# Recurrent-layer activations broadcast straight from SBUF to SBUF, without the DRAM round trip, with W1/W2 re-laid to match

A Trainium2 kernel in raw Bass, reviewed for correctness before it was run.

## The reference

~~~python
import numpy as np
import jax
import jax.numpy as jnp
def _softmax(x, axis=-1):
    return jax.nn.softmax(x, axis=axis)
def _gelu(x):
    return jax.nn.gelu(x, approximate=True)
def _silu(x):
    return jax.nn.silu(x)
def _sigmoid(x):
    return jax.nn.sigmoid(x)
def _layernorm(x, axis=-1, eps=1e-05):
    m = jnp.mean(x, axis=axis, keepdims=True)
    v = jnp.var(x, axis=axis, keepdims=True)
    return (x - m) / jnp.sqrt(v + eps)
def _scatter_add(tgt, idx, src, axis=0):
    return tgt.at[idx].add(src)
def _segment_sum(src, seg, n):
    return jax.ops.segment_sum(src, seg, n)
kernel_name = 'mk_dlrm_tower_d1_rec_r8_b2b877'
def setup_inputs(seed: int=0):
    np.random.seed(seed)
    _w = jnp.asarray
    def _rec_inputs():
        import jax
        import jax.numpy as jnp
        _tk = jax.random.key(seed)
        dense_ctx = jax.random.normal(jax.random.fold_in(_tk, 190), (512, 16), jnp.float32)
        ids = jnp.stack([jax.random.randint(jax.random.fold_in(_tk, 200 + f), (512,), 0, v, jnp.int32) for f, v in enumerate([125000, 1250, 125000, 125000, 1250, 12500, 1250, 1000, 12500, 125000, 1000, 125000, 12500, 1000, 1000, 1000, 1250, 12500, 125000, 1250, 125000, 1000, 1250, 1000, 1250, 1250, 1250, 1250, 12500, 1000, 1250, 1000])], axis=1)
        tbl_0 = 0.05 * jax.random.normal(jax.random.fold_in(_tk, 500 + 0), (125000, 16), jnp.float32)
        tbl_1 = 0.05 * jax.random.normal(jax.random.fold_in(_tk, 500 + 1), (1250, 16), jnp.float32)
        tbl_2 = 0.05 * jax.random.normal(jax.random.fold_in(_tk, 500 + 2), (125000, 16), jnp.float32)
        tbl_3 = 0.05 * jax.random.normal(jax.random.fold_in(_tk, 500 + 3), (125000, 16), jnp.float32)
        tbl_4 = 0.05 * jax.random.normal(jax.random.fold_in(_tk, 500 + 4), (1250, 16), jnp.float32)
        tbl_5 = 0.05 * jax.random.normal(jax.random.fold_in(_tk, 500 + 5), (12500, 16), jnp.float32)
        tbl_6 = 0.05 * jax.random.normal(jax.random.fold_in(_tk, 500 + 6), (1250, 16), jnp.float32)
        tbl_7 = 0.05 * jax.random.normal(jax.random.fold_in(_tk, 500 + 7), (1000, 16), jnp.float32)
        tbl_8 = 0.05 * jax.random.normal(jax.random.fold_in(_tk, 500 + 8), (12500, 16), jnp.float32)
        tbl_9 = 0.05 * jax.random.normal(jax.random.fold_in(_tk, 500 + 9), (125000, 16), jnp.float32)
        tbl_10 = 0.05 * jax.random.normal(jax.random.fold_in(_tk, 500 + 10), (1000, 16), jnp.float32)
        tbl_11 = 0.05 * jax.random.normal(jax.random.fold_in(_tk, 500 + 11), (125000, 16), jnp.float32)
        tbl_12 = 0.05 * jax.random.normal(jax.random.fold_in(_tk, 500 + 12), (12500, 16), jnp.float32)
        tbl_13 = 0.05 * jax.random.normal(jax.random.fold_in(_tk, 500 + 13), (1000, 16), jnp.float32)
        tbl_14 = 0.05 * jax.random.normal(jax.random.fold_in(_tk, 500 + 14), (1000, 16), jnp.float32)
        tbl_15 = 0.05 * jax.random.normal(jax.random.fold_in(_tk, 500 + 15), (1000, 16), jnp.float32)
        tbl_16 = 0.05 * jax.random.normal(jax.random.fold_in(_tk, 500 + 16), (1250, 16), jnp.float32)
        tbl_17 = 0.05 * jax.random.normal(jax.random.fold_in(_tk, 500 + 17), (12500, 16), jnp.float32)
        tbl_18 = 0.05 * jax.random.normal(jax.random.fold_in(_tk, 500 + 18), (125000, 16), jnp.float32)
        tbl_19 = 0.05 * jax.random.normal(jax.random.fold_in(_tk, 500 + 19), (1250, 16), jnp.float32)
        tbl_20 = 0.05 * jax.random.normal(jax.random.fold_in(_tk, 500 + 20), (125000, 16), jnp.float32)
        tbl_21 = 0.05 * jax.random.normal(jax.random.fold_in(_tk, 500 + 21), (1000, 16), jnp.float32)
        tbl_22 = 0.05 * jax.random.normal(jax.random.fold_in(_tk, 500 + 22), (1250, 16), jnp.float32)
        tbl_23 = 0.05 * jax.random.normal(jax.random.fold_in(_tk, 500 + 23), (1000, 16), jnp.float32)
        tbl_24 = 0.05 * jax.random.normal(jax.random.fold_in(_tk, 500 + 24), (1250, 16), jnp.float32)
        tbl_25 = 0.05 * jax.random.normal(jax.random.fold_in(_tk, 500 + 25), (1250, 16), jnp.float32)
        tbl_26 = 0.05 * jax.random.normal(jax.random.fold_in(_tk, 500 + 26), (1250, 16), jnp.float32)
        tbl_27 = 0.05 * jax.random.normal(jax.random.fold_in(_tk, 500 + 27), (1250, 16), jnp.float32)
        tbl_28 = 0.05 * jax.random.normal(jax.random.fold_in(_tk, 500 + 28), (12500, 16), jnp.float32)
        tbl_29 = 0.05 * jax.random.normal(jax.random.fold_in(_tk, 500 + 29), (1000, 16), jnp.float32)
        tbl_30 = 0.05 * jax.random.normal(jax.random.fold_in(_tk, 500 + 30), (1250, 16), jnp.float32)
        tbl_31 = 0.05 * jax.random.normal(jax.random.fold_in(_tk, 500 + 31), (1000, 16), jnp.float32)
        _rk = jax.random.fold_in(_tk, 7)
        W_top1 = 0.0693375 * jax.random.normal(jax.random.fold_in(_tk, 801), (208, 512), jnp.float32)
        W_top2 = 0.0441942 * jax.random.normal(jax.random.fold_in(_tk, 802), (512, 256), jnp.float32)
        W_top3 = 0.0625 * jax.random.normal(jax.random.fold_in(_tk, 803), (256, 1), jnp.float32)
        b_top1 = jnp.zeros((512,), jnp.float32)
        b_top2 = jnp.zeros((256,), jnp.float32)
        return (dense_ctx, ids, tbl_0, tbl_1, tbl_2, tbl_3, tbl_4, tbl_5, tbl_6, tbl_7, tbl_8, tbl_9, tbl_10, tbl_11, tbl_12, tbl_13, tbl_14, tbl_15, tbl_16, tbl_17, tbl_18, tbl_19, tbl_20, tbl_21, tbl_22, tbl_23, tbl_24, tbl_25, tbl_26, tbl_27, tbl_28, tbl_29, tbl_30, tbl_31, W_top1, b_top1, W_top2, b_top2, W_top3)
    dense_ctx, ids, tbl_0, tbl_1, tbl_2, tbl_3, tbl_4, tbl_5, tbl_6, tbl_7, tbl_8, tbl_9, tbl_10, tbl_11, tbl_12, tbl_13, tbl_14, tbl_15, tbl_16, tbl_17, tbl_18, tbl_19, tbl_20, tbl_21, tbl_22, tbl_23, tbl_24, tbl_25, tbl_26, tbl_27, tbl_28, tbl_29, tbl_30, tbl_31, W_top1, b_top1, W_top2, b_top2, W_top3 = _rec_inputs()
    def _L0_rec_setup():
        import jax, jax.numpy as jnp
        import numpy as np
        B, M, D = (2048, 32, 16)
        LAYERS = [64, 64, 64]
        key = jax.random.key(seed)
        ks = jax.random.split(key, 4)
        inp = {'embeddings': jax.random.normal(ks[0], (B, M, D), dtype=jnp.float32)}
        hk_1 = M
        for i, hk in enumerate(LAYERS):
            scale = (2.0 / (M * hk_1 + hk)) ** 0.5
            inp[f'W{i}'] = jax.random.normal(ks[i + 1], (M, hk_1, hk), dtype=jnp.float32) * scale
            hk_1 = hk
        return inp
    _L0_rec_all = _L0_rec_setup()
    _L0_rec_in = {k: v for k, v in _L0_rec_all.items() if k in ('W0', 'W1', 'W2')}
    del _L0_rec_all
    return {'dense_ctx': dense_ctx, 'ids': ids, 'tbl_0': tbl_0, 'tbl_1': tbl_1, 'tbl_2': tbl_2, 'tbl_3': tbl_3, 'tbl_4': tbl_4, 'tbl_5': tbl_5, 'tbl_6': tbl_6, 'tbl_7': tbl_7, 'tbl_8': tbl_8, 'tbl_9': tbl_9, 'tbl_10': tbl_10, 'tbl_11': tbl_11, 'tbl_12': tbl_12, 'tbl_13': tbl_13, 'tbl_14': tbl_14, 'tbl_15': tbl_15, 'tbl_16': tbl_16, 'tbl_17': tbl_17, 'tbl_18': tbl_18, 'tbl_19': tbl_19, 'tbl_20': tbl_20, 'tbl_21': tbl_21, 'tbl_22': tbl_22, 'tbl_23': tbl_23, 'tbl_24': tbl_24, 'tbl_25': tbl_25, 'tbl_26': tbl_26, 'tbl_27': tbl_27, 'tbl_28': tbl_28, 'tbl_29': tbl_29, 'tbl_30': tbl_30, 'tbl_31': tbl_31, 'W_top1': W_top1, 'b_top1': b_top1, 'W_top2': W_top2, 'b_top2': b_top2, 'W_top3': W_top3, 'L0_rec_W0': _L0_rec_in['W0'], 'L0_rec_W1': _L0_rec_in['W1'], 'L0_rec_W2': _L0_rec_in['W2']}
def reference(dense_ctx, ids, tbl_0, tbl_1, tbl_2, tbl_3, tbl_4, tbl_5, tbl_6, tbl_7, tbl_8, tbl_9, tbl_10, tbl_11, tbl_12, tbl_13, tbl_14, tbl_15, tbl_16, tbl_17, tbl_18, tbl_19, tbl_20, tbl_21, tbl_22, tbl_23, tbl_24, tbl_25, tbl_26, tbl_27, tbl_28, tbl_29, tbl_30, tbl_31, W_top1, b_top1, W_top2, b_top2, W_top3, L0_rec_W0, L0_rec_W1, L0_rec_W2):
    import jax
    import jax.numpy as jnp
    def _L0_rec_ref(embeddings, W0, W1, W2):
        import jax, jax.numpy as jnp
        import numpy as np
        B, M, D = (2048, 32, 16)
        LAYERS = [64, 64, 64]
        x0 = embeddings
        xk = x0
        outs = []
        for W in (W0, W1, W2):
            xk = jax.nn.relu(jnp.einsum('bmd,bhd,mhk->bkd', x0, xk, W))
            outs.append(jnp.sum(xk, axis=2))
        return jnp.concatenate(outs, axis=1)
    e = jnp.stack([tbl_0[ids[:, 0]], tbl_1[ids[:, 1]], tbl_2[ids[:, 2]], tbl_3[ids[:, 3]], tbl_4[ids[:, 4]], tbl_5[ids[:, 5]], tbl_6[ids[:, 6]], tbl_7[ids[:, 7]], tbl_8[ids[:, 8]], tbl_9[ids[:, 9]], tbl_10[ids[:, 10]], tbl_11[ids[:, 11]], tbl_12[ids[:, 12]], tbl_13[ids[:, 13]], tbl_14[ids[:, 14]], tbl_15[ids[:, 15]], tbl_16[ids[:, 16]], tbl_17[ids[:, 17]], tbl_18[ids[:, 18]], tbl_19[ids[:, 19]], tbl_20[ids[:, 20]], tbl_21[ids[:, 21]], tbl_22[ids[:, 22]], tbl_23[ids[:, 23]], tbl_24[ids[:, 24]], tbl_25[ids[:, 25]], tbl_26[ids[:, 26]], tbl_27[ids[:, 27]], tbl_28[ids[:, 28]], tbl_29[ids[:, 29]], tbl_30[ids[:, 30]], tbl_31[ids[:, 31]]], axis=1)
    z = _L0_rec_ref(e, L0_rec_W0, L0_rec_W1, L0_rec_W2)
    z = z.reshape(z.shape[0], -1)
    h = jnp.concatenate([z, dense_ctx], axis=1)
    h = jnp.maximum(h @ W_top1 + b_top1, 0.0)
    h = jnp.maximum(h @ W_top2 + b_top2, 0.0)
    y = h @ W_top3
    return y
_drawn_inputs = setup_inputs
def setup_inputs(seed=0):
    import zlib
    import numpy as np
    out = dict(_drawn_inputs(seed))
    spreads = {'b_top1': (0.0, 2.0), 'b_top2': (0.0, 0.8)}
    factors = {'tbl_0': 8.0,
     'tbl_1': 8.0,
     'tbl_2': 8.0,
     'tbl_3': 8.0,
     'tbl_4': 8.0,
     'tbl_5': 8.0,
     'tbl_6': 8.0,
     'tbl_7': 8.0,
     'tbl_8': 8.0,
     'tbl_9': 8.0,
     'tbl_10': 8.0,
     'tbl_11': 8.0,
     'tbl_12': 8.0,
     'tbl_13': 8.0,
     'tbl_14': 8.0,
     'tbl_15': 8.0,
     'tbl_16': 8.0,
     'tbl_17': 8.0,
     'tbl_18': 8.0,
     'tbl_19': 8.0,
     'tbl_20': 8.0,
     'tbl_21': 8.0,
     'tbl_22': 8.0,
     'tbl_23': 8.0,
     'tbl_24': 8.0,
     'tbl_25': 8.0,
     'tbl_26': 8.0,
     'tbl_27': 8.0,
     'tbl_28': 8.0,
     'tbl_29': 8.0,
     'tbl_30': 8.0,
     'tbl_31': 8.0,
     'L0_rec_W0': 3.596,
     'L0_rec_W1': 8.0,
     'L0_rec_W2': 8.0,
     'dense_ctx': 7.472}
    for name, (base, spread) in spreads.items():
        noise = np.random.default_rng([zlib.crc32(name.encode()), seed]).standard_normal(out[name].shape)
        drawn = base * np.exp(spread * noise) if base else spread * noise
        out[name] = jnp.asarray(drawn.astype(out[name].dtype))
    for name, factor in factors.items():
        out[name] = (out[name] * factor).astype(out[name].dtype)
    return out
~~~

## The kernel before

This version passed the check below.

~~~python
from contextlib import ExitStack
import numpy as np
import concourse.bass as bass
from concourse import mybir
F32 = mybir.dt.float32
I32 = mybir.dt.int32
ALU = mybir.AluOpType
ACT = mybir.ActivationFunctionType
AXIS = mybir.AxisListType
B, M, D, K = 512, 32, 16, 64
TB = 32
C = TB * D
NP = B // (2 * TB)
NI, NJ = M // 8, K // 16
JV = NJ - 1
NH = M // 16
CH0 = (3, 2)
MIXED = 16 * 4
G = M // 4
UNITS = 4
RING = 5
SLOTS = 3
H1, H2 = 512, 256
N1, N2 = H1 // 128, H2 // 128
EARLY = NP - 2
LATE = (NP - EARLY) * 2 * TB
COUNT_0 = (0, 0, 1)
def vector_units_before(p):
    return 3 * UNITS * p - 2 * UNITS
def slots_before(p):
    return (2 + 2 * UNITS) * p - 2 * UNITS
def ring_slot(k):
    return k % RING
def starts_before(p):
    return 2 * p - 2
def pool_units_before(p):
    return 2 * UNITS * p - 2 * UNITS
def build(nc, table, ids, base, odd_h16, w0, w0_mirror, w12, dense, w_top1, b_top1, w_top2, b_top2, w_top3, out):
    x0_dram = nc.dram_tensor("x0_rows", (2, 2, M, C), F32).ap()
    x_dram = [nc.dram_tensor(f"x{n + 1}_rows", (2 * K, C), F32).ap() for n in range(2)]
    with ExitStack() as ctx:
        def sb(name, shape, dt=F32):
            return ctx.enter_context(nc.sbuf_tensor(name, shape, dt))
        def sem(name):
            return ctx.enter_context(nc.semaphore(name))
        ids_all = sb("ids_all", [128, NP, 2 * G], I32)
        table_base = sb("table_base", [128, 2 * G], I32)
        row_index = [sb(f"row_index{n}", [128, 2 * G], I32) for n in range(2)]
        gathered_rows = [sb(f"gathered_rows{n}", [128, 2, G, D]) for n in range(2)]
        x0_forms = sb("x0_forms", [128, SLOTS, 2, NI, C])
        h_forms = sb("h_forms", [128, 2, NH + 1, C])
        x0_mixed = sb("x0_mixed", [128, 2, C])
        x_forms = [sb(f"x{n + 1}_forms", [128, 2, NJ, C]) for n in range(2)]
        z_vector = sb("z_vector", [128, RING, JV * 2, C])
        z_pool = sb("z_pool", [128, UNITS, 2, C])
        w0_plain = sb("w0_plain", [128, 5, K])
        w0_extra = sb("w0_extra", [128, 4, K])
        fold_odd = sb("fold_odd", [128, 1])
        w12_sb = sb("w12_sb", [128, 2, NJ, NI, K])
        x_sb = [sb(f"x{n + 1}_sb", [128, C]) for n in range(3)]
        d_sums = sb("d_sums", [128, 3, NP * TB])
        top_in = sb("top_in", [128, 2, 2, NP * TB])
        w_top1_sb = sb("w_top1_sb", [128, 2, H1])
        w_top2_sb = sb("w_top2_sb", [128, N1, H2])
        w_top3_sb = sb("w_top3_sb", [128, N2])
        b_top1_sb = sb("b_top1_sb", [128, N1])
        b_top2_sb = sb("b_top2_sb", [128, N2])
        hidden_at = [0]
        def hidden(blocks, columns):
            at = hidden_at[0]
            hidden_at[0] += blocks * columns
            return h_forms[:].rearrange("p t j c -> p (t j c)")[:, at:at + blocks * columns].rearrange(
                "p (k c) -> p k c", k=blocks)
        hidden1, hidden2 = hidden(N1, EARLY * 2 * TB), hidden(N2, EARLY * 2 * TB)
        late1, late2 = hidden(N1, LATE), hidden(N2, LATE)
        y_sb = x0_mixed[0:1, 0]
        x0_psum = ctx.enter_context(nc.psum_tensor("x0_psum", [128, 2, 2, C], F32))
        result = [ctx.enter_context(nc.psum_tensor(f"result{n}", [128, C], F32)) for n in range(3)]
        y_psum = ctx.enter_context(nc.psum_tensor("y_psum", [128, B], F32))
        early_banks = [result[0], y_psum, result[1]]
        late1_psum = [x0_psum[:, t, 0].rearrange("p (k c) -> p k c", c=LATE) for t in range(2)]
        late2_psum = [x0_psum[:, t, 1] for t in range(2)]
        late3_psum = result[2]
        ids_loaded = sem("ids_loaded")
        w0_loaded = sem("w0_loaded")
        w12_loaded = sem("w12_loaded")
        top_loaded = sem("top_loaded")
        w0_folded = sem("w0_folded")
        index_ready = sem("index_ready")
        gathers_begun = sem("gathers_begun")
        rows_gathered = [[sem(f"rows_gathered_{which}_t{t}") for t in range(2)] for which in ("even", "odd")]
        x0_stored = [sem(f"x0_stored_t{t}") for t in range(2)]
        x0_loaded = [sem(f"x0_loaded_t{t}") for t in range(2)]
        h_loaded = [sem(f"h_loaded_t{t}") for t in range(2)]
        mixed_loaded = [sem(f"mixed_loaded_t{t}") for t in range(2)]
        x_stored = [sem(f"x{n + 1}_stored") for n in range(2)]
        x_loaded = [[sem(f"x{n + 1}_loaded_t{t}") for t in range(2)] for n in range(2)]
        x0_copied = sem("x0_copied")
        z_vector_ready = sem("z_vector_ready")
        z_start_ready = sem("z_start_ready")
        z_vector_used = sem("z_vector_used")
        z_pool_ready = sem("z_pool_ready")
        z_pool_used = sem("z_pool_used")
        x_ready = [sem(f"x{n + 1}_ready") for n in range(3)]
        x_summed = [sem(f"x{n + 1}_summed") for n in range(3)]
        early_in_ready = sem("early_in_ready")
        early_summed = sem("early_summed")
        early_ready = sem("early_ready")
        late_in_ready = sem("late_in_ready")
        late1_summed = sem("late1_summed")
        late2_summed = sem("late2_summed")
        late3_summed = sem("late3_summed")
        late1_by_scalar = sem("late1_by_scalar")
        late1_by_vector = sem("late1_by_vector")
        late2_by_scalar = sem("late2_by_scalar")
        late2_by_vector = sem("late2_by_vector")
        y_ready = sem("y_ready")
        y_stored = sem("y_stored")
        block = ctx.enter_context(nc.Block())
        @block.sync
        def _(sp):
            def store_x0(parity, gathered, loaded_before=None, mixed_before=None, tiles=(0, 1)):
                for t in tiles:
                    if loaded_before is not None:
                        sp.wait_ge(x0_loaded[t], loaded_before)
                        sp.wait_ge(h_loaded[t], loaded_before)
                        sp.wait_ge(mixed_loaded[t], mixed_before)
                    sp.wait_ge(rows_gathered[parity][t], gathered)
                    sp.dma_start(x0_dram[parity, t].rearrange("(g m) (b d) -> (m b) g d", m=4, d=D),
                                 gathered_rows[parity][:, t]).then_inc(x0_stored[t], 16)
            def load_h(parity, t):
                sp.dma_start(h_forms[:, t, 0:NH].rearrange("p j c -> p (j c)"),
                             x0_dram[parity, t].rearrange("(h j) c -> h (j c)", j=NH)
                             .unsqueeze(1).broadcast_to([16, 8, NH * C])).then_inc(h_loaded[t], 16)
            def load_mixed(parity, t):
                rows = x0_dram[parity, t].rearrange("(m q) c -> q m c", q=4)
                for s in range(2):
                    half = slice(64 * s, 64 * s + 64)
                    sp.dma_start(x0_mixed[half, t], rows[2 + s].unsqueeze(1).broadcast_to([8, 8, C])
                                 ).then_inc(mixed_loaded[t], 16)
                    sp.dma_start(h_forms[half, t, NH], rows[2 + s].unsqueeze(0).broadcast_to([8, 8, C])
                                 ).then_inc(mixed_loaded[t], 16)
            def load_x0(parity, t, slot):
                sp.dma_start(x0_forms[:, slot, t].rearrange("p i c -> p (i c)"),
                             x0_dram[parity, t].rearrange("(m i) c -> m (i c)", i=NI)
                             .unsqueeze(0).broadcast_to([16, 8, NI * C])).then_inc(x0_loaded[t], 16)
            def store_x(n, pairs):
                sp.wait_ge(x_ready[n], pairs)
                sp.dma_start(x_dram[n], x_sb[n][:]).then_inc(x_stored[n], 16)
            def load_x(n, pairs_16, forms=None):
                forms = x_forms[n] if forms is None else forms
                sp.wait_ge(x_stored[n], pairs_16)
                for t in range(2):
                    sp.dma_start(forms[:, t].rearrange("p j c -> p (j c)"),
                                 x_dram[n][K * t:K * t + K].rearrange("(h j) c -> h (j c)", j=NJ)
                                 .unsqueeze(1).broadcast_to([16, 8, NJ * C])).then_inc(x_loaded[n][t], 16)
            def x_reread(n, pairs_16):
                for t in range(2):
                    sp.wait_ge(x_loaded[n][t], pairs_16)
            sp.dma_start(ids_all[:], ids).then_inc(ids_loaded, 16)
            gathered = 16 * G
            for t in range(2):
                store_x0(0, gathered, tiles=(t,))
                sp.wait_ge(x0_stored[t], 16)
                load_h(0, t)
                load_x0(0, t, 0)
            for t in range(2):
                load_mixed(0, t)
            store_x0(1, gathered, tiles=(0,))
            sp.wait_ge(x0_copied, 1)
            sp.wait_ge(x0_stored[0], 2 * 16)
            load_x0(1, 0, 1)
            sp.wait_ge(z_vector_ready, 3)
            load_mixed(1, 0)
            store_x0(1, gathered, tiles=(1,))
            sp.wait_ge(z_vector_ready, UNITS)
            load_h(1, 0)
            sp.wait_ge(x0_stored[1], 2 * 16)
            load_h(1, 1)
            load_x0(1, 1, 1)
            store_x(0, 1)
            load_mixed(1, 1)
            load_x(0, 16, x_forms[1])
            store_x0(0, 2 * gathered, loaded_before=16, mixed_before=MIXED)
            x_reread(0, 16)
            store_x(0, 2)
            load_x(0, 2 * 16)
            sp.wait_ge(z_vector_ready, 2 * UNITS)
            for t in range(2):
                sp.wait_ge(x0_stored[t], 3 * 16)
                load_h(0, t)
                load_x0(0, t, 2)
            for t in range(2):
                load_mixed(0, t)
            store_x(1, 1)
            sp.wait_ge(z_vector_ready, 3 * UNITS)
            sp.wait_ge(z_pool_ready, UNITS)
            load_x(1, 16)
            store_x0(1, 2 * gathered, loaded_before=2 * 16, mixed_before=2 * MIXED)
            def step(p, parity, load_next=True, store_second_next=True):
                held = (lambda x: x) if isinstance(p, int) else (lambda x: sp.snap(sp.to_reg(x)))
                slot = held((p + 1) % SLOTS)
                next_parity, mixed_there = 1 - parity, held(MIXED * (p + 1))
                this, next_ = held(p), held(p + 1)
                vector_before, pool_before = held(vector_units_before(p)), held(pool_units_before(p))
                vector_layer_2 = held(vector_units_before(p) + 2 * UNITS)
                pool_layer_2 = held(pool_units_before(p) + UNITS)
                p_16, p1_16, p2_16, last_16 = (held(16 * (p + k)) for k in (0, 1, 2, -1))
                rows_there = held(gathered * ((p - parity) // 2 + 2))
                x_reread(0, p_16)
                store_x(0, next_)
                sp.wait_ge(z_vector_ready, vector_before)
                sp.wait_ge(z_pool_ready, pool_before)
                load_x(0, p1_16)
                x_reread(1, last_16)
                store_x(1, this)
                sp.wait_ge(z_vector_ready, vector_layer_2)
                sp.wait_ge(z_pool_ready, pool_layer_2)
                if load_next:
                    for t in range(2):
                        sp.wait_ge(x0_stored[t], p2_16)
                        load_h(next_parity, t)
                        load_x0(next_parity, t, slot)
                    for t in range(2):
                        load_mixed(next_parity, t)
                load_x(1, p_16)
                if store_second_next:
                    store_x0(parity, rows_there, loaded_before=p1_16, mixed_before=mixed_there)
            with sp.Fori(2, NP - 3, 2) as p:
                step(p, 0)
                step(p + 1, 1)
            step(NP - 2, 0, store_second_next=False)
            step(NP - 1, 1, load_next=False, store_second_next=False)
            x_reread(1, 16 * (NP - 1))
            store_x(1, NP)
            sp.wait_ge(z_vector_ready, vector_units_before(NP) + UNITS)
            sp.wait_ge(z_pool_ready, pool_units_before(NP) + UNITS)
            load_x(1, 16 * NP)
            for k, samples in enumerate((slice(0, EARLY * 2 * TB), slice(EARLY * 2 * TB, B))):
                sp.wait_ge(y_ready, k + 1)
                sp.dma_start(out[samples].rearrange("b o -> o b"), y_sb[:, samples]).then_inc(y_stored, 16)
            sp.wait_ge(y_stored, 32)
        @block.gpsimd
        def _(pool):
            def new_index(p, parity):
                if not (isinstance(p, int) and p < 2):
                    for t in range(2):
                        pool.wait_ge(x0_stored[t], 16 * (p - 1))
                nc.gpsimd.tensor_tensor(row_index[parity][:], ids_all[:, p], table_base[:], ALU.add
                                        ).then_inc(index_ready, 1)
                pool.wait_ge(index_ready, p + 1)
                pool.sem_inc(gathers_begun, 1)
            def gather(t, parity):
                for g in range(G):
                    at = t * G + g
                    nc.gpsimd.indirect_dma_start(
                        gathered_rows[parity][:, t, g], None, table,
                        bass.IndirectOffsetOnAxis(ap=row_index[parity][:, at:at + 1], axis=0)
                    ).then_inc(rows_gathered[parity][t], 16)
            def products(n, p, slot, before, first=False, forms=None):
                forms = x_forms[n] if forms is None else forms
                for u in range(UNITS):
                    half, t = divmod(u, 2)
                    if half == 0:
                        pool.wait_ge(x_loaded[n][t], 16 * (p + 1))
                    if not first:
                        pool.wait_ge(z_pool_used, before + u - UNITS + 1)
                    nc.gpsimd.tensor_tensor(
                        z_pool[:, u],
                        x0_forms[:, slot, t, half::2],
                        forms[:, t, NJ - 1].unsqueeze(1).broadcast_to([128, 2, C]),
                        ALU.mult).then_inc(z_pool_ready, 1)
            pool.wait_ge(ids_loaded, 32)
            for p in range(3):
                new_index(p, p % 2)
                gather(0, p % 2)
                gather(1, p % 2)
            new_index(3, 1)
            gather(0, 1)
            products(0, 0, 0, 0, first=True, forms=x_forms[1])
            products(0, 1, 1, UNITS)
            gather(1, 1)
            def step(p, parity, slot, last_slot, gather_second_next=True):
                products(1, p - 2, last_slot, pool_units_before(p))
                if gather_second_next:
                    new_index(p + 2, parity)
                    gather(0, parity)
                products(0, p, slot, pool_units_before(p) + UNITS)
                if gather_second_next:
                    gather(1, parity)
            with pool.Fori(2, NP - 3, 2) as first:
                for parity in range(2):
                    p = first + parity
                    step(p, parity, pool.snap(p % SLOTS), pool.snap((p - 2) % SLOTS))
            for p in (NP - 2, NP - 1):
                step(p, p % 2, p % SLOTS, (p - 2) % SLOTS, gather_second_next=False)
            for n in range(2):
                products(1, NP - 2 + n, (NP - 2 + n) % SLOTS, pool_units_before(NP) + n * UNITS)
        @block.scalar
        def _(act):
            def relu(n, p, consumed):
                act.wait_ge(z_vector_used if n == 0 else z_pool_used, consumed)
                act.wait_ge(x_summed[n], p + COUNT_0[n])
                if n < 2:
                    act.wait_ge(x_stored[n], 16 * p)
                nc.scalar.activation(x_sb[n][:], result[n][:], ACT.Relu).then_inc(x_ready[n], 1)
            def copies(slot, before, layer_0=None, relus=(), first=False, between={}):
                for u in range(UNITS):
                    half, t = divmod(u, 2)
                    if half == 0 and layer_0 is not None:
                        act.wait_ge(x0_loaded[t], 16 * (layer_0 + 1))
                    if not (first and u < 2):
                        act.wait_ge(z_vector_ready, before + u - 1)
                    if half == 1 and layer_0 is not None:
                        nc.scalar.activation(x0_psum[:, t, 0], x0_forms[:, slot, t, 1], ACT.Copy)
                        act.wait_ge(mixed_loaded[t], MIXED * (layer_0 + 1))
                        nc.scalar.activation(x0_psum[:, t, 1], x0_mixed[:, t], ACT.Copy).then_inc(x0_copied, 1)
                    else:
                        nc.scalar.activation(x0_psum[:, t], x0_forms[:, slot, t, half::2],
                                             ACT.Copy).then_inc(x0_copied, 1)
                    if u == 2:
                        for r in relus:
                            relu(*r)
                    if u in between:
                        between[u]()
            act.dma_start(table_base[:], base).then_inc(ids_loaded, 16)
            act.sem_inc(x_ready[2], COUNT_0[2])
            act.dma_start(w0_plain[:], w0).then_inc(w0_loaded, 16)
            act.dma_start(w0_extra[:], w0_mirror).then_inc(w0_loaded, 16)
            act.dma_start(fold_odd[:], odd_h16).then_inc(w0_loaded, 16)
            act.dma_start(w12_sb[:], w12).then_inc(w12_loaded, 16)
            act.dma_start(w_top1_sb[:, 0], w_top1[0:128]).then_inc(top_loaded, 16)
            act.dma_start(w_top1_sb[0:K + D, 1], w_top1[128:128 + K + D]).then_inc(top_loaded, 16)
            act.dma_start(top_in[K:K + D, 1], dense).then_inc(top_loaded, 16)
            act.dma_start(w_top2_sb[:], w_top2).then_inc(top_loaded, 16)
            act.dma_start(w_top3_sb[:], w_top3).then_inc(top_loaded, 16)
            act.dma_start(b_top1_sb[:], b_top1).then_inc(top_loaded, 16)
            act.dma_start(b_top2_sb[:], b_top2).then_inc(top_loaded, 16)
            copies(0, 0, layer_0=0, first=True)
            relu(0, 0, 2)
            copies(1, UNITS, layer_0=1)
            copies(0, 2 * UNITS, relus=[(0, 1, 4)])
            copies(1, 3 * UNITS, relus=[(1, 0, UNITS)])
            with act.Fori(2, NP, SLOTS) as first:
                for k in range(SLOTS):
                    p, slot = first + k, (2 + k) % SLOTS
                    before, pool_before = vector_units_before(p), pool_units_before(p)
                    copies(slot, before, layer_0=p)
                    copies((slot - 2) % SLOTS, before + UNITS,
                           relus=[(0, p, slots_before(p) + 2), (1, p - 1, pool_before)])
                    copies(slot, before + 2 * UNITS, relus=[(2, p - 2, pool_before + UNITS)])
            def top_block(n, t, pairs, ready):
                nc.scalar.activation(top_in[K * (n % 2):K * (n % 2) + K, n // 2, t, TB * pairs[0]:TB * pairs[1]],
                                     d_sums[K * t:K * t + K, n, TB * pairs[0]:TB * pairs[1]],
                                     ACT.Copy).then_inc(ready, 1)
            def y_out(pairs, bank):
                nc.scalar.activation(
                    y_sb.rearrange("o (p t b) -> o t p b", t=2, b=TB)[:, :, pairs[0]:pairs[1]],
                    bank[0:1, 0:(pairs[1] - pairs[0]) * 2 * TB].rearrange("o (t p b) -> o t p b", t=2, b=TB),
                    ACT.Copy).then_inc(y_ready, 1)
            def early_inputs():
                for n in range(3):
                    act.wait_ge(x_summed[n], EARLY + COUNT_0[n])
                    for t in range(2):
                        top_block(n, t, (0, EARLY), early_in_ready)
            def early(k):
                act.wait_ge(early_summed, k + 1)
                bank = early_banks[k % 3]
                if k < N1:
                    nc.scalar.activation(hidden1[:, k, 0:EARLY * 2 * TB], bank[:, 0:EARLY * 2 * TB], ACT.Relu,
                                         bias=b_top1_sb[:, k:k + 1]).then_inc(early_ready, 1)
                elif k < N1 + N2:
                    nc.scalar.activation(hidden2[:, k - N1, 0:EARLY * 2 * TB], bank[:, 0:EARLY * 2 * TB], ACT.Relu,
                                         bias=b_top2_sb[:, k - N1:k - N1 + 1]).then_inc(early_ready, 1)
                else:
                    y_out((0, EARLY), bank)
            act.wait_ge(top_loaded, 16 * 7)
            before, pool_before = vector_units_before(NP), pool_units_before(NP)
            copies((NP - 2) % SLOTS, before, relus=[(1, NP - 1, pool_before)], between={1: early_inputs})
            copies((NP - 1) % SLOTS, before + UNITS, relus=[(2, NP - 2, pool_before + UNITS)],
                   between={0: lambda: early(0), 1: lambda: early(1)})
            for n in range(2):
                act.wait_ge(x_summed[n], NP)
                for t in range(2):
                    top_block(n, t, (EARLY, NP), late_in_ready)
            for k in range(2, N1 + 1):
                early(k)
            relu(2, NP - 1, pool_before + 2 * UNITS)
            act.wait_ge(x_summed[2], NP + COUNT_0[2])
            top_block(2, 0, (EARLY, NP), late_in_ready)
            early(N1 + 1)
            act.wait_ge(late1_summed, 1)
            for k in range(N1 // 2):
                nc.scalar.activation(late1[:, k], late1_psum[0][:, k], ACT.Relu,
                                     bias=b_top1_sb[:, k:k + 1]).then_inc(late1_by_scalar, 1)
            early(N1 + N2)
            act.wait_ge(late2_summed, 1)
            nc.scalar.activation(late2[:, 0], late2_psum[0][:, 0:LATE], ACT.Relu,
                                 bias=b_top2_sb[:, 0:1]).then_inc(late2_by_scalar, 1)
            act.wait_ge(late3_summed, 1)
            y_out((EARLY, NP), late3_psum)
        @block.vector
        def _(dve):
            def sum_d(n, p):
                dve.wait_ge(x_ready[n], p + 1 + COUNT_0[n])
                nc.vector.tensor_reduce(d_sums[:, n, bass.ds(p * TB, TB)],
                                        x_sb[n][:].rearrange("p (b d) -> p b d", d=D),
                                        AXIS.X, ALU.add).then_inc(x_summed[n], 1)
            def may_multiply(copied, used):
                dve.wait_ge(x0_copied, copied)
                if used is not None:
                    dve.wait_ge(z_vector_used, used)
            def unit(z, left, right, copied, used):
                may_multiply(copied, used)
                nc.vector.tensor_tensor(z, left, right, ALU.mult).then_inc(z_vector_ready, 1)
            def layer_0(p, before, filled, start=0):
                for u in range(UNITS):
                    half, t = divmod(u, 2)
                    z = z_vector[:, ring_slot(start + t)]
                    if half == 0:
                        dve.wait_ge(h_loaded[t], 16 * (p + 1))
                        may_multiply(before + u + 1, must_be_used(filled, t))
                        nc.vector.tensor_tensor(z[:, 2], x0_psum[:, t, 1], h_forms[:, t, 1], ALU.mult)
                        nc.vector.tensor_tensor(z[:, 0:2], x0_psum[:, t, 0].unsqueeze(1).broadcast_to([128, 2, C]),
                                                h_forms[:, t, 0:2], ALU.mult).then_inc(z_vector_ready, 1)
                    else:
                        dve.wait_ge(mixed_loaded[t], MIXED * (p + 1))
                        unit(z[:, 3:5], x0_psum[:, t], h_forms[:, t, 1:3], before + u + 1, None)
            def layer(n, p, before, filled, start, forms=None):
                forms = x_forms[n] if forms is None else forms
                for u in range(UNITS):
                    t = u % 2
                    if u < 2:
                        dve.wait_ge(x_loaded[n][t], 16 * (p + 1))
                    z = z_vector[:, ring_slot(start + u)].rearrange("p (j i) c -> p j i c", i=2)
                    may_multiply(before + u + 1, must_be_used(filled, u))
                    for j, j_end in ((0, 1), (1, JV)) if u == 1 else ((0, JV),):
                        done = nc.vector.tensor_tensor(
                            z[:, j:j_end],
                            x0_psum[:, t].unsqueeze(1).broadcast_to([128, j_end - j, 2, C]),
                            forms[:, t, j:j_end].unsqueeze(2).broadcast_to([128, j_end - j, 2, C]), ALU.mult)
                        done.then_inc(z_vector_ready if j_end == JV else z_start_ready, 1)
            def must_be_used(filled, k):
                if isinstance(filled, int) and filled + k < RING:
                    return None
                return filled + k - RING + 1
            dve.sem_inc(x_summed[2], COUNT_0[2])
            dve.wait_ge(w0_loaded, 48)
            nc.vector.tensor_tensor(w0_plain[:, 1:3], w0_plain[:, 1:3], w0_extra[:, 1:3], ALU.add
                                    ).then_inc(w0_folded, 1)
            for c in (0, 3):
                nc.vector.scalar_tensor_tensor(w0_plain[:, c], w0_extra[:, c], fold_odd[:, 0:1], w0_plain[:, c],
                                               ALU.mult, ALU.add).then_inc(w0_folded, 1)
            layer_0(0, 0, 0, -12)
            layer_0(1, UNITS, 2, -10)
            sum_d(0, 0)
            layer(0, 0, 2 * UNITS, 4, -8, forms=x_forms[1])
            sum_d(0, 1)
            layer(0, 1, 3 * UNITS, 8, -4)
            sum_d(1, 0)
            with dve.Fori(2, NP) as p:
                before, filled = vector_units_before(p), slots_before(p)
                layer_0(p, before, filled)
                layer(1, p - 2, before + UNITS, filled + 2, 2)
                sum_d(0, p)
                sum_d(1, p - 1)
                layer(0, p, before + 2 * UNITS, filled + 2 + UNITS, 2 + UNITS)
                sum_d(2, p - 2)
            layer(1, NP - 2, vector_units_before(NP), slots_before(NP), 0)
            sum_d(1, NP - 1)
            layer(1, NP - 1, vector_units_before(NP) + UNITS, slots_before(NP) + UNITS, UNITS)
            sum_d(2, NP - 2)
            sum_d(2, NP - 1)
            dve.wait_ge(x_summed[2], NP + COUNT_0[2])
            nc.vector.tensor_copy(top_in[0:K, 1, 1, TB * EARLY:TB * NP],
                                  d_sums[K:2 * K, 2, TB * EARLY:TB * NP]).then_inc(late_in_ready, 1)
            dve.wait_ge(late1_summed, 2)
            for k in range(N1 // 2, N1):
                nc.vector.tensor_scalar(late1[:, k], late1_psum[1][:, k - N1 // 2], b_top1_sb[:, k:k + 1], 0.0,
                                        ALU.add, ALU.max).then_inc(late1_by_vector, 1)
            dve.wait_ge(late2_summed, 2)
            nc.vector.tensor_scalar(late2[:, 1], late2_psum[1][:, 0:LATE], b_top2_sb[:, 1:2], 0.0,
                                    ALU.add, ALU.max).then_inc(late2_by_vector, 1)
        @block.tensor
        def _(pe):
            def side_by_side(n, weights, z, slots, first, last):
                for t in range(2):
                    done = nc.tensor.matmul(result[n][K * t:K * t + K], weights, z[:, slots[t]],
                                            start=first, stop=last)
                return done
            def layer_0(p, before, start=0):
                slots = ring_slot(start), ring_slot(start + 1)
                if not (isinstance(p, int) and p == 0):
                    pe.wait_ge(x_ready[0], p)
                for half in range(2):
                    pe.wait_ge(z_vector_ready, before + 2 * half + 2)
                    for c in range(CH0[half]):
                        done = side_by_side(0, w0_plain[:, CH0[0] * half + c], z_vector[:, :, CH0[0] * half + c],
                                            slots, half == 0 and c == 0, half == 1 and c == CH0[1] - 1)
                done.then_inc(z_vector_used, 2)
            def layer(n, p, before, starts, pool_before, start, between={}):
                if not (isinstance(p, int) and p == 0):
                    pe.wait_ge(x_ready[n + 1], p + COUNT_0[n + 1])
                for half in range(2):
                    slots = ring_slot(start + 2 * half), ring_slot(start + 2 * half + 1)
                    if half == 0:
                        pe.wait_ge(z_vector_ready, before + 1)
                        pe.wait_ge(z_start_ready, starts + 1)
                    for c in range(JV * 2):
                        if (half, c) in ((0, 2), (1, 0)):
                            pe.wait_ge(z_vector_ready, before + 2 * half + 2)
                        done = side_by_side(n + 1, w12_sb[:, n, c // 2, half + 2 * (c % 2)],
                                            z_vector[:, :, c], slots, half == 0 and c == 0, False)
                    done.then_inc(z_vector_used, 2)
                    for k in between.get((half, "vector"), ()):
                        early(k)
                    pe.wait_ge(z_pool_ready, pool_before + 2 * half + 2)
                    for c in range(2):
                        done = side_by_side(n + 1, w12_sb[:, n, NJ - 1, half + 2 * c],
                                            z_pool[:, :, c], (2 * half, 2 * half + 1), False, half == 1 and c == 1)
                    done.then_inc(z_pool_used, 2)
                    for k in between.get((half, "pool"), ()):
                        early(k)
            def early(k):
                if k == 0:
                    pe.wait_ge(top_loaded, 16 * 7)
                    pe.wait_ge(early_in_ready, 6)
                if k == 2:
                    pe.wait_ge(x_ready[1], NP)
                if k >= 3:
                    pe.wait_ge(early_ready, k - 2)
                bank = early_banks[k % 3]
                if k < N1:
                    for half, rows in enumerate((128, K + D)):
                        done = nc.tensor.matmul(
                            bank[:, 0:EARLY * 2 * TB], w_top1_sb[0:rows, half, 128 * k:128 * k + 128],
                            top_in[0:rows, half, :, 0:EARLY * TB], start=half == 0, stop=half == 1)
                elif k < N1 + N2:
                    pe.wait_ge(early_ready, N1)
                    for n in range(N1):
                        done = nc.tensor.matmul(
                            bank[:, 0:EARLY * 2 * TB], w_top2_sb[:, n, 128 * (k - N1):128 * (k - N1) + 128],
                            hidden1[:, n], start=n == 0, stop=n == N1 - 1)
                else:
                    pe.wait_ge(early_ready, N1 + N2)
                    for n in range(N2):
                        done = nc.tensor.matmul(bank[0:1, 0:EARLY * 2 * TB], w_top3_sb[:, n:n + 1],
                                                hidden2[:, n], start=n == 0, stop=n == N2 - 1)
                done.then_inc(early_summed, 1)
            pe.wait_ge(w0_loaded, 48)
            pe.wait_ge(w0_folded, 3)
            layer_0(0, 0, -12)
            layer_0(1, UNITS, -10)
            pe.wait_ge(w12_loaded, 16)
            layer(0, 0, 2 * UNITS, 0, 0, -8)
            layer(0, 1, 3 * UNITS, 1, UNITS, -4)
            with pe.Fori(2, NP) as p:
                before, pool_before = vector_units_before(p), pool_units_before(p)
                layer_0(p, before)
                layer(1, p - 2, before + UNITS, starts_before(p), pool_before, 2)
                layer(0, p, before + 2 * UNITS, starts_before(p) + 1, pool_before + UNITS, 2 + UNITS)
            before, pool_before = vector_units_before(NP), pool_units_before(NP)
            layer(1, NP - 2, before, starts_before(NP), pool_before, 0, {(0, "vector"): [0], (0, "pool"): [1]})
            layer(1, NP - 1, before + UNITS, starts_before(NP) + 1, pool_before + UNITS, UNITS,
                  {(0, "vector"): [2], (0, "pool"): [3], (1, "vector"): [N1]})
            early(N1 + 1)
            pe.wait_ge(late_in_ready, 6)
            pe.wait_ge(z_vector_ready, before + 2 * UNITS)
            for k in range(N1):
                for half, rows in enumerate((128, K + D)):
                    done = nc.tensor.matmul(
                        late1_psum[k // 2][:, k % 2], w_top1_sb[0:rows, half, 128 * k:128 * k + 128],
                        top_in[0:rows, half, :, EARLY * TB:NP * TB], start=half == 0, stop=half == 1)
                if k % 2:
                    done.then_inc(late1_summed, 1)
            early(N1 + N2)
            for m in range(N2):
                for k in range(N1):
                    if k < N1 // 2:
                        pe.wait_ge(late1_by_scalar, k + 1)
                    else:
                        pe.wait_ge(late1_by_vector, k - N1 // 2 + 1)
                    done = nc.tensor.matmul(late2_psum[m][:, 0:LATE], w_top2_sb[:, k, 128 * m:128 * m + 128],
                                            late1[:, k], start=k == 0, stop=k == N1 - 1)
                done.then_inc(late2_summed, 1)
            pe.wait_ge(late2_by_scalar, 1)
            nc.tensor.matmul(late3_psum[0:1, 0:LATE], w_top3_sb[:, 0:1], late2[:, 0], start=True, stop=False)
            pe.wait_ge(late2_by_vector, 1)
            nc.tensor.matmul(late3_psum[0:1, 0:LATE], w_top3_sb[:, 1:2], late2[:, 1],
                             start=False, stop=True).then_inc(late3_summed, 1)
def kernel(**inputs):
    import concourse.bacc as bacc
    from concourse.bass_utils import run_bass_kernel_spmd
    a = {name: np.asarray(x) for name, x in inputs.items()}
    tables = [a[f"tbl_{m}"] for m in range(M)]
    starts = np.cumsum([0] + [t.shape[0] for t in tables[:-1]]).astype(np.int32)
    base = np.tile(np.repeat(starts.reshape(G, 4).T, TB, axis=0), (1, 2))
    ids = a["ids"].reshape(NP, 2, TB, G, 4).transpose(4, 2, 0, 1, 3).reshape(128, NP, 2 * G)
    def chunks(w, nj):
        return w.reshape(8, NI, 16, nj, K).transpose(2, 0, 3, 1, 4).reshape(128, nj, NI, K)
    w0 = a["L0_rec_W0"]
    plain, mirror = chunks(w0, NH), chunks(w0.transpose(1, 0, 2), NH)
    mixed = [w0[2 + s::4, 2 + s::4].reshape(64, K) for s in range(2)]
    w0_used = np.stack([plain[:, 0, 0], plain[:, 1, 0], plain[:, 1, 2], plain[:, 1, 1], np.concatenate(mixed)],
                       axis=1)
    w0_mirror = np.stack([mirror[:, 0, 0], mirror[:, 1, 0], mirror[:, 1, 2], mirror[:, 1, 1]], axis=1)
    odd_h16 = (np.arange(128) // 8 % 2).astype(np.float32).reshape(128, 1)
    w12 = np.stack([chunks(a["L0_rec_W1"], NJ), chunks(a["L0_rec_W2"], NJ)], axis=1)
    dense = a["dense_ctx"].reshape(NP, 2, TB, D).transpose(3, 1, 0, 2).reshape(D, 2, NP * TB)
    arrays = {
        "table": np.concatenate(tables, axis=0), "ids": ids, "base": base, "odd_h16": odd_h16,
        "w0": w0_used, "w0_mirror": w0_mirror, "w12": w12, "dense": dense,
        "w_top1": a["W_top1"], "b_top1": a["b_top1"].reshape(N1, 128).T,
        "w_top2": a["W_top2"].reshape(N1, 128, H2).transpose(1, 0, 2),
        "b_top2": a["b_top2"].reshape(N2, 128).T,
        "w_top3": a["W_top3"].reshape(N2, 128).T,
    }
    arrays = {name: np.ascontiguousarray(x) for name, x in arrays.items()}
    nc = bacc.Bacc("TRN2", target_bir_lowering=False, num_devices=1)
    ins = [nc.dram_tensor(name, x.shape, mybir.dt.from_np(x.dtype), kind="ExternalInput").ap()
           for name, x in arrays.items()]
    out = nc.dram_tensor("y", (B, 1), F32, kind="ExternalOutput").ap()
    build(nc, *ins, out)
    return run_bass_kernel_spmd(nc, [arrays], core_ids=[0]).results[0]["y"]
~~~

## The change

The ReLU outputs of layers 1 and 2 used to be stored to DRAM and read back as a broadcast over 128 partitions. The change drops that scratch and its semaphores. `load_x` now copies each block of 16 rows of `x_sb[n]` directly into `forms[:, t, j]`, repeated over eight partitions, with four DMAs per tile. Row `16*j + h` now lands in block `j`, so the host packs W1 and W2 with `chunks_by_block`, and the ReLU that refills `x_sb` waits for the broadcasts instead of the store.

~~~diff
--- before.py
+++ after.py
@@ -36,9 +36,8 @@
 def pool_units_before(p):
     return 2 * UNITS * p - 2 * UNITS
 def build(nc, table, ids, base, odd_h16, w0, w0_mirror, w12, dense, w_top1, b_top1, w_top2, b_top2, w_top3, out):
     x0_dram = nc.dram_tensor("x0_rows", (2, 2, M, C), F32).ap()
-    x_dram = [nc.dram_tensor(f"x{n + 1}_rows", (2 * K, C), F32).ap() for n in range(2)]
     with ExitStack() as ctx:
         def sb(name, shape, dt=F32):
             return ctx.enter_context(nc.sbuf_tensor(name, shape, dt))
         def sem(name):
@@ -92,9 +91,8 @@
         x0_stored = [sem(f"x0_stored_t{t}") for t in range(2)]
         x0_loaded = [sem(f"x0_loaded_t{t}") for t in range(2)]
         h_loaded = [sem(f"h_loaded_t{t}") for t in range(2)]
         mixed_loaded = [sem(f"mixed_loaded_t{t}") for t in range(2)]
-        x_stored = [sem(f"x{n + 1}_stored") for n in range(2)]
         x_loaded = [[sem(f"x{n + 1}_loaded_t{t}") for t in range(2)] for n in range(2)]
         x0_copied = sem("x0_copied")
         z_vector_ready = sem("z_vector_ready")
         z_start_ready = sem("z_start_ready")
@@ -143,21 +141,16 @@
             def load_x0(parity, t, slot):
                 sp.dma_start(x0_forms[:, slot, t].rearrange("p i c -> p (i c)"),
                              x0_dram[parity, t].rearrange("(m i) c -> m (i c)", i=NI)
                              .unsqueeze(0).broadcast_to([16, 8, NI * C])).then_inc(x0_loaded[t], 16)
-            def store_x(n, pairs):
+            def load_x(n, pairs, forms=None):
+                forms = x_forms[n] if forms is None else forms
                 sp.wait_ge(x_ready[n], pairs)
-                sp.dma_start(x_dram[n], x_sb[n][:]).then_inc(x_stored[n], 16)
-            def load_x(n, pairs_16, forms=None):
-                forms = x_forms[n] if forms is None else forms
-                sp.wait_ge(x_stored[n], pairs_16)
-                for t in range(2):
-                    sp.dma_start(forms[:, t].rearrange("p j c -> p (j c)"),
-                                 x_dram[n][K * t:K * t + K].rearrange("(h j) c -> h (j c)", j=NJ)
-                                 .unsqueeze(1).broadcast_to([16, 8, NJ * C])).then_inc(x_loaded[n][t], 16)
-            def x_reread(n, pairs_16):
-                for t in range(2):
-                    sp.wait_ge(x_loaded[n][t], pairs_16)
+                for j in range(NJ):
+                    for t in range(2):
+                        rows = x_sb[n][K * t + 16 * j:K * t + 16 * j + 16]
+                        sp.dma_start(forms[:, t, j], rows.unsqueeze(1).broadcast_to([16, 8, C])
+                                     ).then_inc(x_loaded[n][t], 16)
             sp.dma_start(ids_all[:], ids).then_inc(ids_loaded, 16)
             gathered = 16 * G
             for t in range(2):
                 store_x0(0, gathered, tiles=(t,))
@@ -177,26 +170,22 @@
             load_h(1, 0)
             sp.wait_ge(x0_stored[1], 2 * 16)
             load_h(1, 1)
             load_x0(1, 1, 1)
-            store_x(0, 1)
             load_mixed(1, 1)
-            load_x(0, 16, x_forms[1])
+            load_x(0, 1, x_forms[1])
             store_x0(0, 2 * gathered, loaded_before=16, mixed_before=MIXED)
-            x_reread(0, 16)
-            store_x(0, 2)
-            load_x(0, 2 * 16)
+            load_x(0, 2)
             sp.wait_ge(z_vector_ready, 2 * UNITS)
             for t in range(2):
                 sp.wait_ge(x0_stored[t], 3 * 16)
                 load_h(0, t)
                 load_x0(0, t, 2)
             for t in range(2):
                 load_mixed(0, t)
-            store_x(1, 1)
             sp.wait_ge(z_vector_ready, 3 * UNITS)
             sp.wait_ge(z_pool_ready, UNITS)
-            load_x(1, 16)
+            load_x(1, 1)
             store_x0(1, 2 * gathered, loaded_before=2 * 16, mixed_before=2 * MIXED)
             def step(p, parity, load_next=True, store_second_next=True):
                 held = (lambda x: x) if isinstance(p, int) else (lambda x: sp.snap(sp.to_reg(x)))
                 slot = held((p + 1) % SLOTS)
@@ -204,17 +193,13 @@
                 this, next_ = held(p), held(p + 1)
                 vector_before, pool_before = held(vector_units_before(p)), held(pool_units_before(p))
                 vector_layer_2 = held(vector_units_before(p) + 2 * UNITS)
                 pool_layer_2 = held(pool_units_before(p) + UNITS)
-                p_16, p1_16, p2_16, last_16 = (held(16 * (p + k)) for k in (0, 1, 2, -1))
+                p1_16, p2_16 = (held(16 * (p + k)) for k in (1, 2))
                 rows_there = held(gathered * ((p - parity) // 2 + 2))
-                x_reread(0, p_16)
-                store_x(0, next_)
                 sp.wait_ge(z_vector_ready, vector_before)
                 sp.wait_ge(z_pool_ready, pool_before)
-                load_x(0, p1_16)
-                x_reread(1, last_16)
-                store_x(1, this)
+                load_x(0, next_)
                 sp.wait_ge(z_vector_ready, vector_layer_2)
                 sp.wait_ge(z_pool_ready, pool_layer_2)
                 if load_next:
                     for t in range(2):
@@ -222,21 +207,19 @@
                         load_h(next_parity, t)
                         load_x0(next_parity, t, slot)
                     for t in range(2):
                         load_mixed(next_parity, t)
-                load_x(1, p_16)
+                load_x(1, this)
                 if store_second_next:
                     store_x0(parity, rows_there, loaded_before=p1_16, mixed_before=mixed_there)
             with sp.Fori(2, NP - 3, 2) as p:
                 step(p, 0)
                 step(p + 1, 1)
             step(NP - 2, 0, store_second_next=False)
             step(NP - 1, 1, load_next=False, store_second_next=False)
-            x_reread(1, 16 * (NP - 1))
-            store_x(1, NP)
             sp.wait_ge(z_vector_ready, vector_units_before(NP) + UNITS)
             sp.wait_ge(z_pool_ready, pool_units_before(NP) + UNITS)
-            load_x(1, 16 * NP)
+            load_x(1, NP)
             for k, samples in enumerate((slice(0, EARLY * 2 * TB), slice(EARLY * 2 * TB, B))):
                 sp.wait_ge(y_ready, k + 1)
                 sp.dma_start(out[samples].rearrange("b o -> o b"), y_sb[:, samples]).then_inc(y_stored, 16)
             sp.wait_ge(y_stored, 32)
@@ -261,9 +244,9 @@
                 forms = x_forms[n] if forms is None else forms
                 for u in range(UNITS):
                     half, t = divmod(u, 2)
                     if half == 0:
-                        pool.wait_ge(x_loaded[n][t], 16 * (p + 1))
+                        pool.wait_ge(x_loaded[n][t], 16 * NJ * (p + 1))
                     if not first:
                         pool.wait_ge(z_pool_used, before + u - UNITS + 1)
                     nc.gpsimd.tensor_tensor(
                         z_pool[:, u],
@@ -300,10 +283,11 @@
         def _(act):
             def relu(n, p, consumed):
                 act.wait_ge(z_vector_used if n == 0 else z_pool_used, consumed)
                 act.wait_ge(x_summed[n], p + COUNT_0[n])
-                if n < 2:
-                    act.wait_ge(x_stored[n], 16 * p)
+                if n < 2 and not (isinstance(p, int) and p == 0):
+                    for t in range(2):
+                        act.wait_ge(x_loaded[n][t], 16 * NJ * p)
                 nc.scalar.activation(x_sb[n][:], result[n][:], ACT.Relu).then_inc(x_ready[n], 1)
             def copies(slot, before, layer_0=None, relus=(), first=False, between={}):
                 for u in range(UNITS):
                     half, t = divmod(u, 2)
@@ -597,16 +581,18 @@
     base = np.tile(np.repeat(starts.reshape(G, 4).T, TB, axis=0), (1, 2))
     ids = a["ids"].reshape(NP, 2, TB, G, 4).transpose(4, 2, 0, 1, 3).reshape(128, NP, 2 * G)
     def chunks(w, nj):
         return w.reshape(8, NI, 16, nj, K).transpose(2, 0, 3, 1, 4).reshape(128, nj, NI, K)
+    def chunks_by_block(w):
+        return w.reshape(8, NI, NJ, 16, K).transpose(3, 0, 2, 1, 4).reshape(128, NJ, NI, K)
     w0 = a["L0_rec_W0"]
     plain, mirror = chunks(w0, NH), chunks(w0.transpose(1, 0, 2), NH)
     mixed = [w0[2 + s::4, 2 + s::4].reshape(64, K) for s in range(2)]
     w0_used = np.stack([plain[:, 0, 0], plain[:, 1, 0], plain[:, 1, 2], plain[:, 1, 1], np.concatenate(mixed)],
                        axis=1)
     w0_mirror = np.stack([mirror[:, 0, 0], mirror[:, 1, 0], mirror[:, 1, 2], mirror[:, 1, 1]], axis=1)
     odd_h16 = (np.arange(128) // 8 % 2).astype(np.float32).reshape(128, 1)
-    w12 = np.stack([chunks(a["L0_rec_W1"], NJ), chunks(a["L0_rec_W2"], NJ)], axis=1)
+    w12 = np.stack([chunks_by_block(a["L0_rec_W1"]), chunks_by_block(a["L0_rec_W2"])], axis=1)
     dense = a["dense_ctx"].reshape(NP, 2, TB, D).transpose(3, 1, 0, 2).reshape(D, 2, NP * TB)
     arrays = {
         "table": np.concatenate(tables, axis=0), "ids": ids, "base": base, "odd_h16": odd_h16,
         "w0": w0_used, "w0_mirror": w0_mirror, "w12": w12, "dense": dense,
~~~

## The check

The check is the build for the chip, then a run in the instruction-level simulator with its race detector on. The run must end, and the outputs must be finite and agree with the reference within bounds. The ways it can end:

A. it passes
B. a data race: two accesses to the same memory (SBUF, PSUM or DRAM) that nothing orders, a PSUM bank conflict among them
C. a semaphore race: a wait that different increments can meet, or an increment or clear that is not ordered with a wait and can change what the wait sees
D. deadlock or hang: instructions wait on each other for ever, whether the build finds the cycle, the simulator stops, or the run times out
E. NaN or inf turns up in an output or on the way
F. wrong values: finite, but they differ from the reference by more than the check allows
G. a read of memory that was never written or still holds another tile's data, or an access out of bounds
H. the build refuses the kernel: no space, an operand or instruction that the hardware rules do not allow, or a check of the builder such as low-precision accumulation
I. the chip stops the program with an error

## The review, before the run

**Counts on `x_loaded` (riskiest).** `load_x` now issues `for j in range(NJ)` DMAs per tile, each `.then_inc(x_loaded[n][t], 16)`. One pair therefore adds 64 to each semaphore, where it used to add 16. There are three consumers.
- GpSimd `products` waits `16 * NJ * (p + 1)`, which is the full 64 per pair.
- ScalarE `relu` waits `16 * NJ * p` on both tiles, which is also full.
- VectorE `layer` is untouched by the diff. It still has `dve.wait_ge(x_loaded[n][t], 16 * (p + 1))`.

Trace the first use, `layer(0, 0, 2 * UNITS, 4, -8, forms=x_forms[1])`. VectorE waits for `x_loaded[0][0] >= 16`. Four DMAs (j = 0..3) are outstanding on that semaphore, each worth 16, and nothing orders them among themselves. Any of them, or a mixture of partial completions, can meet the wait. The Trainium skill's page "DMA: Bandwidth & Descriptors" says that DMAs of one queue do not complete in order and that sharing a semaphore in flight lets a wait pass early.

The next instruction reads `forms[:, t, 0:3]`, so it needs j = 0, 1 and 2. In this first use those bytes of `x_forms[1]` were never written before.

At p = 1 the wait is 32, which pair 0's total of 64 already meets. In the loop the wait for pair p needs 16(p+1), while earlier pairs have left 64p. For every p >= 1 the wait therefore guards nothing.

**Can another edge cover it?**
- `sum_d(0, p)` orders VectorE after `x_ready`, which is where the loads begin, not where they end.
- `x0_copied` comes from ScalarE. Its `relu(0, p+1)` waits for pair p's loads, but only after the third copy of this layer. The first two units need only the earlier copies.
- `z_vector_used` comes from TensorE matmuls of earlier layers.
- GpSimd's correct wait reaches VectorE only later, for example through consumption of `z_pool`.

No edge closes the gap. The same hole is an unordered read of `forms` against the DMA writes, and possibly a read of unwritten bytes. The wait comes before the read, so an ambiguous wait is the slightly likelier first report.

**`x_sb` reuse.** The DMAs read `x_sb[n]`. The next `relu` waits for all 64p on both tiles, and `x_summed` covers the VectorE reduction. Safe.

**`x_forms` reuse.** Before `load_x(0, next_)`, SP waits for `vector_units_before(p)` = 12p-8 and `pool_units_before(p)` = 8p-8. These cover every reader of the previous pair. The removed `x_reread` also ordered the old writes before the new ones. GpSimd's full wait followed by `z_pool_ready` still does so for both tiles and all four blocks. The early load into `x_forms[1]` is followed by `load_x(1, 1)` behind `z_vector_ready >= 12` and `z_pool_ready >= 4`, which is safe on the same argument.

**Deadlock.** `relu(0, p)` needs `load_x(0, p)`, which needs `x_ready[0] >= p` and units of earlier layers only. SP's program order is otherwise unchanged. No cycle found.

**Layout.** Partition `8*h + m` of block j holds row `16*j + h`. `chunks_by_block` reshapes to (8, NI, NJ, 16, K) and transposes to (16, 8, NJ, NI, K), which is the same map. W0 keeps `chunks`, and its x0 path is unchanged. Correct.

**DMA legality.** The source is 16 partitions, a step of 0 repeated 8 times, then 512 floats. The destination is 128 partitions of 512 floats. Element counts agree, no later dimension steps partitions on the source, and a repeated source is allowed.

**PSUM and numerics.** Banks, start/stop flags and dtypes are unchanged.

**Least trusted place:** `dve.wait_ge(x_loaded[n][t], 16 * (p + 1))` in the vector block's `layer`.

Chances: A 3%, B 39%, C 45%, D 1%, E 3%, F 2%, G 5%, H 2%, I 0%.

Forecast: C.

## The result

The version failed with a semaphore race.

~~~text
SemaphoreRace: DVE (I-1505) waits for semaphore $119 x1_loaded_t0 >= 16, which can be met by SP (I-93) (incremented it to 16) and also by SP (I-99) (incremented it to 64): on hardware the wait may pass after either.
~~~

## The repair

A later version passed the same check. Against the failing version:

~~~diff
--- before.py
+++ after.py
@@ -415,7 +415,7 @@
                 for u in range(UNITS):
                     t = u % 2
                     if u < 2:
-                        dve.wait_ge(x_loaded[n][t], 16 * (p + 1))
+                        dve.wait_ge(x_loaded[n][t], 16 * NJ * (p + 1))
                     z = z_vector[:, ring_slot(start + u)].rearrange("p (j i) c -> p j i c", i=2)
                     may_multiply(before + u + 1, must_be_used(filled, u))
                     for j, j_end in ((0, 1), (1, JV)) if u == 1 else ((0, JV),):
~~~

## Why

**The fault.** The old `load_x` issued one DMA per tile, so each pair added 16 to `x_loaded[n][t]`. The new one issues four:

`for j in range(NJ):`
`sp.dma_start(forms[:, t, j], rows.unsqueeze(1).broadcast_to([16, 8, C])`
`).then_inc(x_loaded[n][t], 16)`

With `NJ` = 4, one pair now adds 64. Two of the three consumers use the new total. GpSimd's wait was rescaled to `16 * NJ * (p + 1)`, and the ScalarE `relu` has a new wait, in place of the one on `x_stored`, for `16 * NJ * p`. VectorE's `layer` kept `dve.wait_ge(x_loaded[n][t], 16 * (p + 1))`.

**How the message arises.** `x1_loaded_t0` is `x_loaded[0][0]`. On this semaphore VectorE waits for 16 only at p = 0, in `layer(0, 0, 2 * UNITS, 4, -8, forms=x_forms[1])`. The increments come from `load_x(0, 1, x_forms[1])`. For t = 0 its four DMAs are j = 0, 1, 2, 3, taking the count to 16, 32, 48 and 64 in issue order.

The tool names the increment to 16 (I-93) and the one to 64 (I-99). These are the first and the fourth. The numbering fits, since j and t alternate and t = 0 takes every second DMA. Nothing orders the four completions, so whichever comes first can meet `>= 16`.

The wait is followed by reads of `forms[:, t, 0:3]`, in pieces for unit 1. Blocks 0, 1 and 2 are needed, and a count of 16 does not guarantee that all three have landed.

**Later pairs.** The tool stopped at the first wait, but the arithmetic is worse afterwards. Before pair p loads, 64p has already been added, and 64p >= 16(p + 1) for every p >= 1. Those waits do not hold VectorE back for the pair it is about to read. The same line serves n = 1 and t = 1.

**The repair.** The one changed line becomes `dve.wait_ge(x_loaded[n][t], 16 * NJ * (p + 1))`. At p = 0 it asks for 64, which needs all four DMAs.

For later pairs the total is also unambiguous. Pair p + 1 cannot begin loading until `relu(n, p + 1)` has raised `x_ready[n]`, and that relu first waits for `16 * NJ * (p + 1)` on both tiles. Increments of two pairs therefore never mix on one semaphore.

This cures the fault and does not merely quiet the checker: VectorE now starts on a tile only when every block of that tile has landed. A wait for 48 would not do. Although VectorE reads only blocks 0 to 2, block 3 shares the semaphore and its increments could make up part of the 48.

**Not involved.** The repair leaves `chunks_by_block`, the SBUF-to-SBUF source, the removal of `x_dram`, `x_stored` and `x_reread`, and the ScalarE and GpSimd waits as they were. The repaired version passed with all of them.

**Not settled.** The output does not show whether the memory race on `forms`, or a read of unwritten bytes, would have been reported next, nor what values the failing version would have produced. It also does not show why the tool chose the first and fourth increments as its pair.

## On a chip

Yes, it could well do harm. The Trainium skill's page "DMA: Bandwidth & Descriptors" says that when DMAs in flight share a semaphore, an early wait can pass before the data has landed, and reports stale reads of that kind on trn2. By the code, VectorE could then multiply blocks of `x_forms` that are unwritten or hold older rows; this kernel itself was not run on a chip.

## The review in hindsight

The review was right. The deciding step was to list every consumer of `x_loaded` once the increment per pair had gone from 16 to 64, including code outside the diff: "VectorE `layer` is untouched by the diff. It still has `dve.wait_ge(x_loaded[n][t], 16 * (p + 1))`."

It then traced the first use, `layer(0, 0, ...)` on `x_loaded[0][0]`. That is the wait the tool reported, with the value 16. It also looked for another edge that might cover the gap before calling it open.

The choice between B and C was close, at 39% and 45%. It rested on the wait coming before the read, and the run agreed.

One detail is looser than the code. It says ScalarE's copies leave the first two units uncovered. In the first use `relu(0, 1)` runs after the copy at `u == 2`, so by that edge the third unit is uncovered too, and only the fourth is ordered after the full load. From p = 1 on, `relu(0, p + 1)` comes after all four copies of `layer(0, p)`, so that edge covers none of its units. This does not affect the verdict.

## What to carry to other kernels

When one DMA is split into several that increment the same semaphore, search the whole kernel for every wait on that semaphore and rescale each one, including waits in engine blocks that the edit does not touch. A wait below the full total of the group can be met while any one of its members is still in flight, so it does not tell which bytes have landed. Compare the threshold with the total left by earlier trips: here 16(p + 1) against 64p shows a wait that is already met from the second pair on. Check as well that the next group cannot start incrementing before the current total is reached, as the `relu` wait ensures here.
